# Extra tensor-engine warm-up matmuls before the second half's centering and before the first half's output matmuls, with the GPSIMD table builds reordered

A Trainium2 kernel in raw Bass, reviewed for correctness before it was run.

## The reference

~~~python
import numpy as np
import jax
import jax.numpy as jnp
def _softmax(x, axis=-1):
    return jax.nn.softmax(x, axis=axis)
def _gelu(x):
    return jax.nn.gelu(x, approximate=True)
def _silu(x):
    return jax.nn.silu(x)
def _sigmoid(x):
    return jax.nn.sigmoid(x)
def _layernorm(x, axis=-1, eps=1e-05):
    m = jnp.mean(x, axis=axis, keepdims=True)
    v = jnp.var(x, axis=axis, keepdims=True)
    return (x - m) / jnp.sqrt(v + eps)
def _scatter_add(tgt, idx, src, axis=0):
    return tgt.at[idx].add(src)
def _segment_sum(src, seg, n):
    return jax.ops.segment_sum(src, seg, n)
kernel_name = 'mk_conv_preact_d1_conv_nchw384_r4_08fc31'
def setup_inputs(seed: int=0):
    np.random.seed(seed)
    _w = jnp.asarray
    def _rec_inputs():
        import jax
        import jax.numpy as jnp
        _gk = jax.random.key(seed)
        x = -0.0002221 + 1 * jax.random.normal(jax.random.fold_in(_gk, 1), (16, 96, 16, 16), jnp.float32)
        return x
    x = _rec_inputs()
    def _L0_conv_setup():
        import jax, jax.numpy as jnp
        import numpy as np
        BANDLIMIT = 0.5
        STEP_SCALE = 1.0
        LN_EPS = 1e-05
        def _layernorm(x, g, b):
            mu = jnp.mean(x, axis=-1, keepdims=True)
            xc = x - mu
            inv = jax.lax.rsqrt(jnp.mean(xc * xc, axis=-1, keepdims=True) + LN_EPS)
            return xc * inv * g + b
        key = jax.random.key(seed)
        ks = jax.random.split(key, 12)
        B, C, H, W = (16, 96, 16, 16)
        P = 48
        x = jax.random.normal(ks[0], (B, C, H, W), dtype=jnp.float32)
        ln1_g = 1.0 + 0.1 * jax.random.normal(ks[1], (C,), dtype=jnp.float32)
        ln1_b = 0.1 * jax.random.normal(ks[2], (C,), dtype=jnp.float32)
        lam_re = -(0.3 + jax.random.uniform(ks[3], (P,), dtype=jnp.float32))
        lam_im = jnp.pi * jnp.arange(P, dtype=jnp.float32)
        Lambda = jnp.stack([lam_re, lam_im], axis=-1)
        Bmat = jax.random.normal(ks[4], (P, C, 2), dtype=jnp.float32) / np.sqrt(C)
        Cmat = jax.random.normal(ks[5], (C, P, 2), dtype=jnp.float32) / np.sqrt(P)
        D = jax.random.normal(ks[6], (C,), dtype=jnp.float32)
        log_step = jax.random.uniform(ks[7], (P,), dtype=jnp.float32, minval=float(np.log(0.001)), maxval=float(np.log(0.1)))
        ln2_g = 1.0 + 0.1 * jax.random.normal(ks[8], (C,), dtype=jnp.float32)
        ln2_b = 0.1 * jax.random.normal(ks[9], (C,), dtype=jnp.float32)
        W_enc = jax.random.normal(ks[10], (2 * C, C), dtype=jnp.float32) / np.sqrt(C)
        W_dec = jax.random.normal(ks[11], (C, C), dtype=jnp.float32) / np.sqrt(C)
        return {'x': x, 'ln1_g': ln1_g, 'ln1_b': ln1_b, 'Lambda': Lambda, 'Bmat': Bmat, 'Cmat': Cmat, 'D': D, 'log_step': log_step, 'ln2_g': ln2_g, 'ln2_b': ln2_b, 'W_enc': W_enc, 'W_dec': W_dec}
    _L0_conv_all = _L0_conv_setup()
    _L0_conv_in = {k: v for k, v in _L0_conv_all.items() if k in ('ln1_g', 'ln1_b', 'Lambda', 'Bmat', 'Cmat', 'D', 'log_step', 'ln2_g', 'ln2_b', 'W_enc', 'W_dec')}
    del _L0_conv_all
    return {'x': x, 'L0_conv_ln1_g': _L0_conv_in['ln1_g'], 'L0_conv_ln1_b': _L0_conv_in['ln1_b'], 'L0_conv_Lambda': _L0_conv_in['Lambda'], 'L0_conv_Bmat': _L0_conv_in['Bmat'], 'L0_conv_Cmat': _L0_conv_in['Cmat'], 'L0_conv_D': _L0_conv_in['D'], 'L0_conv_log_step': _L0_conv_in['log_step'], 'L0_conv_ln2_g': _L0_conv_in['ln2_g'], 'L0_conv_ln2_b': _L0_conv_in['ln2_b'], 'L0_conv_W_enc': _L0_conv_in['W_enc'], 'L0_conv_W_dec': _L0_conv_in['W_dec']}
def reference(x, L0_conv_ln1_g, L0_conv_ln1_b, L0_conv_Lambda, L0_conv_Bmat, L0_conv_Cmat, L0_conv_D, L0_conv_log_step, L0_conv_ln2_g, L0_conv_ln2_b, L0_conv_W_enc, L0_conv_W_dec):
    import jax
    import jax.numpy as jnp
    def _L0_conv_ref(x, ln1_g, ln1_b, Lambda, Bmat, Cmat, D, log_step, ln2_g, ln2_b, W_enc, W_dec):
        import jax, jax.numpy as jnp
        import numpy as np
        BANDLIMIT = 0.5
        STEP_SCALE = 1.0
        LN_EPS = 1e-05
        def _layernorm(x, g, b):
            mu = jnp.mean(x, axis=-1, keepdims=True)
            xc = x - mu
            inv = jax.lax.rsqrt(jnp.mean(xc * xc, axis=-1, keepdims=True) + LN_EPS)
            return xc * inv * g + b
        Bsz, C, H, W = x.shape
        u = x.reshape(Bsz, C, H * W).transpose(0, 2, 1)
        fx = _layernorm(u, ln1_g, ln1_b)
        res = fx
        lam = Lambda[..., 0] + 1j * Lambda[..., 1]
        Bc = Bmat[..., 0] + 1j * Bmat[..., 1]
        Cc = Cmat[..., 0] + 1j * Cmat[..., 1]
        step = STEP_SCALE * jnp.exp(log_step)
        freqs = step / STEP_SCALE * jnp.abs(Lambda[..., 1]) / (2.0 * jnp.pi)
        mask = (freqs < BANDLIMIT * 0.5).astype(Cc.dtype)
        Cc = Cc * mask
        lam_bar = jnp.exp(lam * step)
        B_bar = ((lam_bar - 1.0) / lam)[:, None] * Bc
        Bu = jnp.einsum('ph,blh->blp', B_bar, fx.astype(B_bar.dtype))
        lam_el = jnp.broadcast_to(lam_bar, Bu.shape)
        def binop(a, b):
            return (a[0] * b[0], b[0] * a[1] + b[1])
        _, xs = jax.lax.associative_scan(binop, (lam_el, Bu), axis=1)
        y = 2.0 * jnp.real(jnp.einsum('hp,blp->blh', Cc, xs)) + D * fx
        y = jax.nn.gelu(y, approximate=False) + res
        fy = _layernorm(y, ln2_g, ln2_b)
        z = fy @ W_enc.T
        z1, z2 = jnp.split(z, 2, axis=-1)
        z = z1 * jax.nn.gelu(z2, approximate=False)
        y = z @ W_dec.T + fy
        return y.transpose(0, 2, 1).reshape(Bsz, C, H, W)
    def _gn(v, G=32, eps=1e-05):
        B_, C_, H_, W_ = v.shape
        g = v.reshape(B_, G, C_ // G, H_, W_)
        m = jnp.mean(g, axis=(2, 3, 4), keepdims=True)
        s = jnp.var(g, axis=(2, 3, 4), keepdims=True)
        return ((g - m) / jnp.sqrt(s + eps)).reshape(v.shape)
    def _ln_c(v, eps=1e-06):
        m = jnp.mean(v, axis=1, keepdims=True)
        s = jnp.var(v, axis=1, keepdims=True)
        return (v - m) / jnp.sqrt(s + eps)
    def _ln_t(v, eps=1e-05):
        m = jnp.mean(v, axis=-1, keepdims=True)
        s = jnp.var(v, axis=-1, keepdims=True)
        return (v - m) / jnp.sqrt(s + eps)
    def _to_tokens(v):
        B_, C_, H_, W_ = v.shape
        return v.reshape(B_, C_, H_ * W_).transpose(0, 2, 1)
    def _from_tokens(t, like):
        B_, C_, H_, W_ = like.shape
        return t.transpose(0, 2, 1).reshape(B_, C_, H_, W_)
    x = x + _L0_conv_ref(_gn(x), L0_conv_ln1_g, L0_conv_ln1_b, L0_conv_Lambda, L0_conv_Bmat, L0_conv_Cmat, L0_conv_D, L0_conv_log_step, L0_conv_ln2_g, L0_conv_ln2_b, L0_conv_W_enc, L0_conv_W_dec)
    return x
_drawn_inputs = setup_inputs
def setup_inputs(seed=0):
    import zlib
    import numpy as np
    out = dict(_drawn_inputs(seed))
    spreads = {}
    factors = {}
    for name, (base, spread) in spreads.items():
        noise = np.random.default_rng([zlib.crc32(name.encode()), seed]).standard_normal(out[name].shape)
        drawn = base * np.exp(spread * noise) if base else spread * noise
        out[name] = jnp.asarray(drawn.astype(out[name].dtype))
    for name, factor in factors.items():
        out[name] = (out[name] * factor).astype(out[name].dtype)
    return out
~~~

## The kernel before

This version passed the check below.

Parts that the change does not touch are left out, as marked.

~~~python
from contextlib import ExitStack
import concourse.bass as bass
from concourse import mybir
import numpy as np
ALU = mybir.AluOpType
ACT = mybir.ActivationFunctionType
F32 = mybir.dt.float32
BF16 = mybir.dt.bfloat16
I32 = mybir.dt.int32
B, C, L = 16, 96, 256
P2 = 96
T = 8
NA = L // T
HB = B // 2
HC = HB * L
RC = HB * NA
TILE = 512
NT = HC // TILE
RT = TILE // RC
CH = 128
NCH = HC // CH
QROW = 8
QSTRIP = 32
LOADS = ((0, 2), (2, 4), (4, 8), (8, 12), (12, 16))
WARM = (10, 2, 14)
WARM_N = 256
FIRST_PM = 4
GROUP = 3
NGRP = GROUP * L
GN_EPS = 1e-5
LN_EPS = 1e-5
POWERS = list(range(T + 1)) + [2 * T, 4 * T, 8 * T, 16 * T]
NK = len(POWERS)
K16 = POWERS.index(2 * T)
NX = 6
NDBL = 4
TWO_PI_HI = 6.28125
TWO_PI_MID = 0.0019340515136718750
TWO_PI_LO = 2 * np.pi - TWO_PI_HI - TWO_PI_MID
PI_BELOW = 3.1415925
ROUND = 1.5 * 2.0 ** 23
RSQRT_SEED = float(0x5F1FFFF9)
RSQRT_SCALE = 64.0 / 9.0
(LR, LI, LS, RHO, NRHO, G1, B1, DD, G2, B2, KV) = range(11)
NS = KV + NK
(M_NM, M_GD, M_GV, M_P, M_ID, M_SW, M_B, M_BS, M_C, M_CS, M_B1, M_WD, M_WE) = [96 * i for i in range(13)]
M_Z = M_WE + 192
ZW = QROW - 1 + QSTRIP
NM = M_Z + ZW
N_EARLY = M_SW
def s5_block(nc, x, small, mats, mask_in, out):
    ctx = ExitStack()
    with ctx:
        def sb(name, shape, dt=F32):
            return ctx.enter_context(nc.sbuf_tensor(name, shape, dt))
        def sem(name):
            return ctx.enter_context(nc.semaphore(name))
        xs = sb("xs", [C, B, L])
        gl = sb("gl", [C, 2, HC])
        xc = sb("xc", [C, 2, HC])
        sq = sb("sq", [C, 2, HC])
        fx = sb("fx", [C + 1, 2, HC])
        w = sb("w", [P2, 2, HC])
        y2 = sb("y2", [C, 2, HC])
        fy = sb("fy", [C, 2, HC])
        res = sb("res", [C, 2, HC])
        Z = sb("Z", [P2, 2, HB, NA])
        zz, gz, ost = w, y2, sq
        sm = sb("sm", [96, NS])
        mt = sb("mt", [96, NM])
        rotT = sb("rotT", [96, T, 96])
        rotX = sb("rotX", [96, 2, NX, 96])
        bst = sb("bst", [96, C + 1])
        bt1 = sb("bt1", [96, C])
        um = sb("um", [C + 1, T, 96])
        yl = sb("yl", [96, 2, T, 96])
        dm = sb("dm", [96, 96])
        wm = sb("wm", [96, WARM_N])
        pm = sb("pm", [96, B, 96])
        bcm = sb("bcm", [128, NCH, 96], BF16)
        cmask = sb("cmask", [128, NCH + 2])
        vecs = sb("vecs", [96, 3])
        db = sb("db", [96, 1])
        tb = sb("tb", [96, 20, NK])
        sc = sb("sc", [96, 21])
        st = sb("st", [C, B, 6])
        gn = sb("gn", [C, 2, 7, HB])
        (G_VAR, G_T, G_U, G_MINUS, G_SCALE, G_SHIFT, G_BIAS) = range(7)
        gdev = sb("gdev", [C, 2, HB, 2])
        rs = sb("rs", [128, 2, 4, CH])
        upper = sb("upper", [128, 2, CH], BF16)
        parts = sb("parts", [128, 2, CH], BF16)
        ps = ctx.enter_context(nc.psum_tensor("ps", [128, 8, TILE], F32))
        in_small, in_early, in_mats, in_mask = sem("in_small"), sem("in_early"), sem("in_mats"), sem("in_mask")
        in_x = [sem(f"in_x{k}") for k in range(len(LOADS))]
        norm_steps = sem("norm_steps")
        par_steps = sem("par_steps")
        pool_chain = sem("pool_chain")
        wm_ready = sem("wm_ready")
        angles_ready = sem("angles_ready")
        sines_ready = sem("sines_ready")
        cos_ready = sem("cos_ready")
        rotcos_ready = sem("rotcos_ready")
        rot_ready = sem("rot_ready")
        bst_ready = sem("bst_ready")
        umat_done = sem("umat_done")
        um_ready = sem("um_ready")
        tables_ready = sem("tables_ready")
        rotx_ready = sem("rotx_ready")
        yl_ready = sem("yl_ready")
        dm_ready = sem("dm_ready")
        bcm_ready = sem("bcm_ready")
        vecs_done = sem("vecs_done")
        vecs_ready = sem("vecs_ready")
        ones_ready = sem("ones_ready")
        gn_stats = sem("gn_stats")
        gn_mean = sem("gn_mean")
        gn_dev = sem("gn_dev")
        gn_var = sem("gn_var")
        gn_shift = sem("gn_shift")
        bias_done = sem("bias_done")
        bias_ready = sem("bias_ready")
        pm_ready = sem("pm_ready")
        centered = [sem("centered1"), sem("centered2")]
        squared = [sem("squared1"), sem("squared2")]
        taken = [sem("taken1"), sem("taken2")]
        variance = [sem("variance1"), sem("variance2")]
        var_read = sem("var_read")
        inv_ready = [sem("inv_ready1"), sem("inv_ready2")]
        inv_bcast = [sem("inv_bcast1"), sem("inv_bcast2")]
        fx_ready = sem("fx_ready")
        fy_ready = sem("fy_ready")
        u_done = sem("u_done")
        w_first = sem("w_first")
        w_local = [sem("w_local_a"), sem("w_local_b")]
        z_sum = sem("z_sum")
        z_seed = sem("z_seed")
        z_ready = sem("z_ready")
        y_done = sem("y_done")
        gl_ready = sem("gl_ready")
        y2_pool = sem("y2_pool")
        y2_vec = sem("y2_vec")
        enc_done = sem("enc_done")
        gz_ready = sem("gz_ready")
        zz_ready = sem("zz_ready")
        dec_done = sem("dec_done")
        res_ready = sem("res_ready")
        out_ready = sem("out_ready")
        stored = sem("stored")
        def bank(H, i):
            return ps[:, 4 * H + i, :]
        def cols(t, H, i, p=96):
            return t[0:p, H, TILE * i:TILE * (i + 1)]
        def rcols(t, H, b, p=96):
            return t[0:p, H, RC * b:RC * (b + 1)]
        def pair(t, j):
            return t.rearrange("c (b x) -> c b x", b=RT)[:, :, CH // RT * j:CH // RT * (j + 1)]
        def s(c, n=1):
            return sm[:, c:c + n]
        def m(c, n=96):
            return mt[:, c:c + n]
        (ANG, XK, NRND, RED, EXM, TMP, SIN, SH, SH2, CM1, COS, SSG, NSS, RK, RSIN, CU, SU, XCO, XSI,
         RSSG) = range(20)
        (STEP, Y1, TH, RE, EXP, REC, NEG, T1, T2, T3, T4, CRE, CIM, DEN, ABSI, MASK, MR, MI, EXP1, REC1, POS) = range(21)
        def tbl(k, n=NK, at=0):
            return tb[:, k, at:at + n]
        def scol(k):
            return sc[:, k:k + 1]
        Z1 = {(0, 0): (0, 0), (0, 1): (0, 2), (0, 2): (1, 1), (0, 3): (1, 3)} | {(1, i): (1, i) for i in range(NT)}
        Z2 = {(0, 0): (0, 1), (0, 1): (0, 3), (0, 2): (1, 2), (0, 3): (1, 0),
              (1, 0): (0, 0), (1, 1): (0, 2), (1, 2): (0, 1), (1, 3): (0, 3)}
        ZD = {(0, 0): (0, 0), (0, 1): (0, 2), (0, 2): (0, 1), (0, 3): (0, 3)} | {(1, i): (1, i) for i in range(NT)}
        block = ctx.enter_context(nc.Block())
        @block.sync
        def _(sp):
            for k, (first, last) in enumerate(LOADS):
                if last == B:
                    sp.dma_start(mt[:, N_EARLY:], mats[:, N_EARLY:]).then_inc(in_mats, 16)
                sp.dma_start(xs[:, first:last, :], x[:, first:last, :]).then_inc(in_x[k], 16)
            for n in range(2 * NT):
                H, i = divmod(n, NT)
                sp.wait_ge(out_ready, n + 1)
                sp.dma_start(out[:, 2 * n:2 * n + 2, :],
                             cols(ost, H, i).rearrange("c (n l) -> c n l", l=L)).then_inc(stored, 16)
            sp.wait_ge(stored, 16 * 2 * NT)
        @block.gpsimd
        def _(pool):
            n = [0]
            def chain(ins):
                n[0] += 1
                ins.then_inc(pool_chain, 1)
            def settle():
                pool.wait_ge(pool_chain, n[0])
            nc.gpsimd.memset(fx[96:97, :, :], 1.0).then_inc(ones_ready, 1)
            nc.gpsimd.memset(Z[:, :, :, 0:1], 0.0).then_inc(ones_ready, 1)
            pool.wait_ge(cos_ready, 1)
            nc.gpsimd.tensor_tensor(
                rotT[:, :, :], m(M_ID).unsqueeze(1).broadcast_to([96, T, 96]),
                tbl(COS, T).unsqueeze(2).broadcast_to([96, T, 96]), ALU.mult).then_inc(rotcos_ready, 1)
            pool.wait_ge(in_mats, 16)
            def combine(dst, mat_a, ca, mat_b, cb, n_mats):
                def mat(c):
                    return m(c).unsqueeze(1).broadcast_to([96, n_mats, 96])
                def coef(c):
                    return c.unsqueeze(2).broadcast_to([96, n_mats, 96])
                chain(nc.gpsimd.tensor_tensor(dst[:, 0], mat(mat_a), coef(ca), ALU.mult))
                chain(nc.gpsimd.tensor_tensor(dst[:, 1], mat(mat_b), coef(cb), ALU.mult))
                settle()
                return nc.gpsimd.tensor_tensor(dst[:, 0], dst[:, 0], dst[:, 1], ALU.add)
            def second_input(H):
                yv = y2[:, H, :].rearrange("c (m b) -> c b m", b=T)
                for i in (0, 2):
                    pool.wait_ge(gl_ready, NT * H + i + 1)
                    nc.gpsimd.tensor_tensor(
                        yv[:, RT * i:RT * (i + 1), :], cols(gl, H, i).rearrange("c (b m) -> c b m", b=RT),
                        cols(fx, H, i).rearrange("c (b m) -> c b m", b=RT), ALU.add).then_inc(y2_pool, 1)
            def residual(H):
                for i in range(NT):
                    pool.wait_ge(fy_ready, NT * H + i + 1)
                    nc.gpsimd.tensor_tensor(
                        cols(res, H, i), cols(fy, H, i),
                        xs[:, HB * H + 2 * i:HB * H + 2 * i + 2, :].rearrange("c n l -> c (n l)"),
                        ALU.add).then_inc(res_ready, 1)
            pool.wait_ge(tables_ready, 1)
            combine(yl, M_C, tbl(CU, T), M_CS, tbl(SU, T), T).then_inc(yl_ready, 1)
            combine(rotX, M_ID, tbl(XCO, NX), M_SW, tbl(XSI, NX), NX).then_inc(rotx_ready, 1)
            pool.wait_ge(yl_ready, 1)
            nc.gpsimd.tensor_tensor(yl[:, 1], yl[:, 0], tbl(RK, T).unsqueeze(2).broadcast_to([96, T, 96]),
                                    ALU.mult).then_inc(yl_ready, 1)
            for H in range(2):
                second_input(H)
                if H:
                    residual(0)
            residual(1)
        @block.scalar
        def _(act):
            act.dma_start(sm[:, :], small).then_inc(in_small, 16)
            act.dma_start(mt[:, 0:N_EARLY], mats[:, 0:N_EARLY]).then_inc(in_early, 16)
            act.dma_start(cmask[:, :], mask_in).then_inc(in_mask, 16)
            act.wait_ge(in_mask, 16)
            nc.scalar.activation(bcm[:, :, :], cmask[:, 0:NCH].unsqueeze(2).broadcast_to([128, NCH, 96]),
                                 ACT.Copy).then_inc(bcm_ready, 1)
            act.wait_ge(angles_ready, 1)
            nc.scalar.activation(tbl(SIN), tbl(RED), ACT.Sin).then_inc(sines_ready, 1)
            nc.scalar.activation(tbl(SH), tbl(RED), ACT.Sin, scale=0.5).then_inc(sines_ready, 1)
            def group_bias(H):
                act.wait_ge(bias_done, H + 1)
                nc.scalar.activation(gn[:, H, G_BIAS, 0:HB], bank(1, 2 * H + 1)[0:96, 2 * HB:3 * HB],
                                     ACT.Copy).then_inc(bias_ready, 1)
            def evacuate_batch(H, n, t, func, ready):
                act.wait_ge(centered[0], HB * H + 2 * (n // 2) + 2)
                if n == 0:
                    act.wait_ge(bias_ready, H + 1)
                nc.scalar.activation(
                    t[:, H, :].rearrange("c (b n a) -> c n b a", b=T, n=HB)[:, n],
                    bank(H, n // 2)[0:96, L * (n % 2):L * (n % 2 + 1)].rearrange("c (a b) -> c b a", b=T),
                    func, bias=gn[:, H, G_BIAS, n:n + 1]).then_inc(ready, 1)
            def centered_values(H, first, last):
                for n in range(first, last):
                    evacuate_batch(H, n, xc, ACT.Identity, taken[0])
            def squares(H, first, last):
                for n in range(first, last):
                    evacuate_batch(H, n, sq, ACT.Square, squared[0])
            def evacuate(H):
                act.wait_ge(vecs_ready, 1)
                for i in range(NT):
                    act.wait_ge(centered[1], NT * H + i + 1)
                    nc.scalar.activation(cols(sq, H, i), bank(H, i)[0:96, :], ACT.Square,
                                         bias=vecs[:, 2:3]).then_inc(squared[1], 1)
                    nc.scalar.activation(cols(xc, H, i), bank(H, i)[0:96, :], ACT.Identity,
                                         bias=vecs[:, 2:3]).then_inc(taken[1], 1)
            def first_state(H):
                act.wait_ge(u_done, NT * H + 1)
                nc.scalar.activation(rcols(w, H, 0), bank(H, 0)[0:96, 0:RC], ACT.Copy).then_inc(w_first, 1)
            def seed(H):
                act.wait_ge(z_sum, (1 + NDBL) * H + 1)
                nc.scalar.activation(
                    Z[:, H, :, 1:], bank(H, NT - 1)[0:96, 0:RC].rearrange("p (n a) -> p n a", a=NA)[:, :, 1:],
                    ACT.Copy).then_inc(z_seed, 1)
            def gelu_y(H):
                for i in range(NT):
                    act.wait_ge(y_done, NT * H + i + 1)
                    nc.scalar.activation(cols(gl, H, i), bank(H, i)[0:96, :], ACT.Gelu,
                                         bias=db[:, 0:1]).then_inc(gl_ready, 1)
            def gelu_z(H, i):
                act.wait_ge(enc_done, NT * H + i + 1)
                nc.scalar.activation(cols(gz, H, i), bank(*Z2[H, i])[0:96, :], ACT.Gelu,
                                     bias=vecs[:, 1:2]).then_inc(gz_ready, 1)
            group_bias(0)
            squares(0, 0, 2)
            centered_values(0, 0, 2)
            squares(0, 2, HB)
            centered_values(0, 2, HB)
            group_bias(1)
            squares(1, 0, 2)
            centered_values(1, 0, 2)
            squares(1, 2, 6)
            act.wait_ge(umat_done, 1)
            nc.scalar.activation(um[:, 0:5, :], bank(0, 2)[0:97, 0:480].rearrange("c (b j) -> c b j", j=96),
                                 ACT.Copy).then_inc(um_ready, 1)
            nc.scalar.activation(um[:, 5:8, :], bank(0, 3)[0:97, 0:288].rearrange("c (b j) -> c b j", j=96),
                                 ACT.Copy).then_inc(um_ready, 1)
            squares(1, 6, HB)
            centered_values(1, 2, HB)
            act.wait_ge(ones_ready, 2)
            first_state(0)
            act.wait_ge(vecs_done, 1)
            nc.scalar.activation(vecs[:, :], bank(1, 1)[0:96, 0:3], ACT.Copy).then_inc(vecs_ready, 1)
            seed(0)
            first_state(1)
            gelu_y(0)
            seed(1)
            evacuate(0)
            gelu_y(1)
            gelu_z(0, 0)
            evacuate(1)
            for i in range(1, NT):
                gelu_z(0, i)
            for i in range(NT):
                gelu_z(1, i)
        @block.tensor
        def _(pe):
            def mm(o, lhsT, rhs, start=True, stop=True):
                return nc.tensor.matmul(o, lhsT, rhs, start=start, stop=stop)
            def group_mean(H):
                pe.wait_ge(gn_stats, HB * (H + 1))
                mm(bank(1, 2 * H)[0:96, 0:2 * HB].rearrange("c (n e) -> c n e", e=2), m(M_NM),
                   st[:, HB * H:HB * (H + 1), 1:5:3]).then_inc(gn_mean, 1)
            def group_variance(H):
                var = bank(1, 2 * H + 1)[0:96, 0:2 * HB].rearrange("c (n e) -> c n e", e=2)
                mm(var, m(M_GV), st[:, HB * H:HB * (H + 1), 2:6:3], stop=False)
                pe.wait_ge(gn_dev, H + 1)
                mm(var, m(M_GD), gdev[:, H], start=False).then_inc(gn_var, 1)
            def group_bias(H):
                pe.wait_ge(gn_shift, H + 1)
                mm(bank(1, 2 * H + 1)[0:96, 2 * HB:3 * HB], m(M_P), gn[:, H, G_SHIFT, 0:HB]).then_inc(bias_done, 1)
            def warm_up(count, free):
                for _ in range(count):
                    mm(free[0:96, 0:96], m(M_P), m(M_P))
            def center_batch(H, n):
                pe.wait_ge(pm_ready, HB * H + n + 1)
                mm(bank(H, n // 2)[0:96, L * (n % 2):L * (n % 2 + 1)], pm[:, HB * H + n, :],
                   xs[:, HB * H + n, :]).then_inc(centered[0], 1)
            def center(H, i):
                mm(bank(H, i)[0:96, :], m(M_P), cols(y2, H, i)).then_inc(centered[1], 1)
            def variances(k, H, i):
                if i == 0:
                    pe.wait_ge(taken[k], NT * H + 1 if k else HB * H + 2)
                pe.wait_ge(squared[k], NT * H + i + 1 if k else HB * H + 2 * (i + 1))
                for g in range(NT):
                    tokens = cols(sq, H, i)[:, CH * g:CH * (g + 1)] if k else pair(cols(sq, H, g), i)
                    strip = bank(H, 0)[QSTRIP * g:QSTRIP * (g + 1), 0:CH]
                    last = mm(strip if k else strip.rearrange("c (b x) -> c b x", b=RT),
                              m(M_Z + QROW - 1 - i, QSTRIP), tokens, start=(i == 0), stop=(i == NT - 1))
                if i == NT - 1:
                    last.then_inc(variance[k], 1)
            def broadcast(k, H):
                pe.wait_ge(inv_ready[k], H + 1)
                for i in range(NT):
                    if k == 0:
                        pe.wait_ge(taken[0], HB * H + 2 * (i + 1))
                        if H == 0 and i >= 2:
                            pe.wait_ge(um_ready, i - 1)
                        if H == 1 and i == 1:
                            pe.wait_ge(vecs_ready, 1)
                    else:
                        pe.wait_ge(taken[1], NT * H + i + 1)
                    for j in range(NT):
                        if k == 0:
                            last = mm(pair(bank(H, i)[0:96, :], j), bcm[:, NT * j + i, :],
                                      parts[:, H, :].rearrange("c (b x) -> c b x", b=RT))
                        else:
                            last = mm(bank(H, i)[0:96, CH * j:CH * (j + 1)], bcm[:, NT * i + j, :], parts[:, H, :])
                    last.then_inc(inv_bcast[k], 1)
            def inputs(H, i):
                pe.wait_ge(fx_ready, NT * H + i + 1)
                for j in range(RT):
                    b = RT * i + j
                    last = mm(bank(H, i)[0:96, RC * j:RC * (j + 1)], um[:, b, :], rcols(fx, H, b, 97))
                last.then_inc(u_done, 1)
            def seed_sum(H):
                pe.wait_ge(w_local[H], T - 1)
                pe.wait_ge(rotx_ready, 1)
                w7 = rcols(w, H, T - 1).rearrange("p (n a) -> p n a", a=NA)
                o = bank(H, NT - 1)[0:96, 0:RC].rearrange("p (n a) -> p n a", a=NA)
                mm(o[:, :, 1:], rotX[:, 0, 0, :], w7[:, :, 0:NA - 1], stop=False)
                mm(o[:, :, 2:], rotX[:, 0, 1, :], w7[:, :, 0:NA - 2], start=False).then_inc(z_sum, 1)
            def doubling(H, k):
                d = 2 ** (k + 1)
                pe.wait_ge(z_seed, H + 1)
                if k:
                    pe.wait_ge(z_ready, NDBL * H + k)
                o = bank(H, NT - 1)[0:96, 0:RC].rearrange("p (n a) -> p n a", a=NA)
                mm(o[:, :, d:], rotX[:, 0, 2 + k, :], Z[:, H, :, 0:NA - d]).then_inc(z_sum, 1)
            def direct(H, i):
                if i < NT - 1:
                    pe.wait_ge(w_local[H], RT * (i + 1) - 1)
                else:
                    pe.wait_ge(z_ready, NDBL * (H + 1))
                mm(bank(H, i)[0:96, :], dm[:, :], cols(fx, H, i), stop=False)
            def local_outputs(H, i):
                for j in range(RT):
                    b = RT * i + j
                    if b:
                        pe.wait_ge(w_local[H], b)
                    mm(bank(H, i)[0:96, RC * j:RC * (j + 1)], yl[:, 0, b, :], rcols(w, H, b),
                       start=False, stop=False)
            def carried_outputs(H, i):
                pe.wait_ge(z_ready, NDBL * (H + 1))
                for j in range(RT):
                    last = mm(bank(H, i)[0:96, RC * j:RC * (j + 1)], yl[:, 1, RT * i + j, :],
                              Z[:, H].rearrange("p n a -> p (n a)"), start=False, stop=(j == RT - 1))
                last.then_inc(y_done, 1)
            def encode(H, i):
                if H == 0:
                    pe.wait_ge(fy_ready, (2, 4, 4, 4)[i])
                    if i == 2:
                        pe.wait_ge(taken[1], NT + 3)
                    if i == 3:
                        pe.wait_ge(taken[1], 2 * NT)
                        pe.wait_ge(var_read, 4)
                else:
                    pe.wait_ge(fy_ready, NT + i + 1)
                    pe.wait_ge(out_ready, (1, 2, 3, 4)[i])
                mm(bank(*Z1[H, i])[0:96, :], m(M_WE), cols(fy, H, i))
                mm(bank(*Z2[H, i])[0:96, :], m(M_WE + 96), cols(fy, H, i)).then_inc(enc_done, 1)
            def decode(H, i):
                pe.wait_ge(zz_ready, NT * H + i + 1)
                mm(bank(*ZD[H, i])[0:96, :], m(M_WD), cols(zz, H, i)).then_inc(dec_done, 1)
            pe.wait_ge(wm_ready, 1)
            for _ in range(WARM[0]):
                mm(bank(0, 3)[0:96, 0:WARM_N], wm[:, 0:96], wm[:, :])
            pe.wait_ge(in_early, 16)
            group_mean(0)
            warm_up(WARM[1], bank(0, 3))
            group_variance(0)
            warm_up(WARM[2], bank(0, 3))
            center_batch(0, 0)
            center_batch(0, 1)
            group_bias(0)
            for n in range(2, HB):
                if n == 6:
                    group_mean(1)
                center_batch(0, n)
            group_variance(1)
            pe.wait_ge(in_mats, 16)
            for i in range(NT):
                variances(0, 0, i)
            center_batch(1, 0)
            group_bias(1)
            center_batch(1, 1)
            for i in range(1, NT):
                if i == NT - 1:
                    pe.wait_ge(bias_ready, 2)
                center_batch(1, 2 * i)
                center_batch(1, 2 * i + 1)
            variances(0, 1, 0)
            variances(0, 1, 1)
            pe.wait_ge(taken[0], HB)
            pe.wait_ge(bst_ready, 1)
            pe.wait_ge(rot_ready, T)
            mm(bank(0, 2)[0:97, 0:480], bst[:, :], rotT[:, 0:5, :])
            mm(bank(0, 3)[0:97, 0:288], bst[:, :], rotT[:, 5:8, :]).then_inc(umat_done, 1)
            pe.wait_ge(bcm_ready, 1)
            broadcast(0, 0)
            pe.wait_ge(ones_ready, 1)
            for i in range(NT):
                if i < 2:
                    variances(0, 1, i + 2)
                inputs(0, i)
            pe.wait_ge(taken[0], HB + 4)
            mm(bank(1, 1)[0:96, 0:1], m(M_WE), s(B2))
            mm(bank(1, 1)[0:96, 1:2], m(M_WE + 96), s(B2))
            mm(bank(1, 1)[0:96, 2:3], m(M_P), s(B1)).then_inc(vecs_done, 1)
            pe.wait_ge(dm_ready, 1)
            pe.wait_ge(yl_ready, 1)
            for i in range(NT - 1):
                direct(0, i)
                local_outputs(0, i)
            seed_sum(0)
            broadcast(0, 1)
            for i in range(NT):
                inputs(1, i)
                doubling(0, i)
            direct(0, NT - 1)
            local_outputs(0, NT - 1)
            pe.wait_ge(yl_ready, 2)
            for i in range(NT):
                carried_outputs(0, i)
            seed_sum(1)
            for i in range(NT - 1):
                direct(1, i)
                local_outputs(1, i)
            pe.wait_ge(y2_pool, 2)
            pe.wait_ge(y2_vec, 2)
            for i in range(NT):
                center(0, i)
                doubling(1, i)
            for i in range(NT):
                variances(1, 0, i)
            direct(1, NT - 1)
            local_outputs(1, NT - 1)
            for i in range(NT):
                carried_outputs(1, i)
            broadcast(1, 0)
            encode(0, 0)
            pe.wait_ge(y2_pool, 4)
            pe.wait_ge(y2_vec, 4)
            for i in range(NT):
                center(1, i)
            encode(0, 1)
            for i in range(NT):
                variances(1, 1, i)
            encode(0, 2)
            decode(0, 0)
            encode(0, 3)
            decode(0, 1)
            decode(0, 2)
            decode(0, 3)
            broadcast(1, 1)
            encode(1, 0)
            encode(1, 1)
            encode(1, 2)
            decode(1, 0)
            encode(1, 3)
            decode(1, 1)
            decode(1, 2)
            decode(1, 3)
        @block.vector
        def _(dve):
            def stt(o, a, sca, b, op0, op1):
                return nc.vector.scalar_tensor_tensor(out=o, in0=a, scalar=sca, in1=b, op0=op0, op1=op1)
            def scaled(o, a, s1, s2, op0, op1=None):
                if s2 is None:
                    return nc.vector.tensor_scalar(o, a, s1, None, op0)
                return nc.vector.tensor_scalar(o, a, s1, s2, op0, op1)
            class Steps:
                def __init__(self, done):
                    self.done, self.count = done, 0
                def add(self, ins):
                    self.count += 1
                    ins.then_inc(self.done, 1)
                def settle(self):
                    dve.wait_ge(self.done, self.count)
                def next_stt(self, *a):
                    self.settle()
                    self.add(stt(*a))
                def next_ts(self, *a):
                    self.settle()
                    self.add(scaled(*a))
                def next_tt(self, *a):
                    self.settle()
                    self.add(nc.vector.tensor_tensor(*a))
            norm, par = Steps(norm_steps), Steps(par_steps)
            def expm1(p, y, arg):
                par.next_ts(y, arg, 1 / 128, -80 / 128, ALU.mult, ALU.max)
                yield
                par.next_ts(p, y, 1 / 120, None, ALU.mult)
                yield
                for c in (1 / 24, 1 / 6, 1 / 2, 1.0):
                    par.next_stt(p, p, c, y, ALU.add, ALU.mult)
                    yield
                for _ in range(7):
                    par.next_stt(p, p, 2.0, p, ALU.add, ALU.mult)
                    yield
            def parameters():
                par.next_stt(scol(REC), s(LS), -1.0, s(LS), ALU.mult, ALU.max)
                yield
                yield from expm1(scol(EXP), scol(Y1), scol(REC))
                par.next_ts(scol(EXP1), scol(EXP), 1.0, None, ALU.add)
                par.add(scaled(scol(NEG), s(LS), 0.0, None, ALU.is_lt))
                par.add(scaled(scol(POS), s(LS), 0.0, None, ALU.is_ge))
                yield
                par.settle()
                par.add(nc.vector.reciprocal(scol(REC1), scol(EXP1)))
                yield
                par.next_tt(scol(T4), scol(REC1), scol(NEG), ALU.mult)
                yield
                par.next_stt(scol(STEP), scol(EXP1), scol(POS), scol(T4), ALU.mult, ALU.add)
                yield
                par.next_tt(scol(TH), s(LI), scol(STEP), ALU.mult)
                par.add(nc.vector.tensor_tensor(scol(RE), s(LR), scol(STEP), ALU.mult))
                yield
                par.next_ts(tbl(ANG), s(KV, NK), scol(TH), None, ALU.mult)
                par.add(scaled(tbl(XK), s(KV, NK), scol(RE), None, ALU.mult))
                yield
                par.next_ts(tbl(NRND), tbl(ANG), 1 / (2 * np.pi), ROUND, ALU.mult, ALU.add)
                yield
                par.next_ts(tbl(NRND), tbl(NRND), -ROUND, None, ALU.add)
                yield
                for part in (TWO_PI_HI, TWO_PI_MID, TWO_PI_LO):
                    par.next_stt(tbl(ANG), tbl(NRND), -float(part), tbl(ANG), ALU.mult, ALU.add)
                    yield
                par.settle()
                scaled(tbl(RED), tbl(ANG), PI_BELOW, -PI_BELOW, ALU.min, ALU.max).then_inc(angles_ready, 1)
                yield
                yield from expm1(tbl(EXM), tbl(TMP), tbl(XK))
                dve.wait_ge(sines_ready, 2)
                par.next_tt(tbl(SH2), tbl(SH), tbl(SH), ALU.mult)
                par.add(scaled(tbl(NSS), tbl(SIN), s(RHO), None, ALU.mult))
                par.add(scaled(tbl(RK), tbl(EXM), 1.0, None, ALU.add))
                yield
                par.next_ts(tbl(CM1), tbl(SH2), -2.0, None, ALU.mult)
                par.add(nc.vector.tensor_tensor(tbl(RSIN), tbl(RK), tbl(SIN), ALU.mult))
                par.add(nc.vector.tensor_tensor(scol(T2), s(LR), s(LR), ALU.mult))
                yield
                par.settle()
                scaled(tbl(COS), tbl(CM1), 1.0, None, ALU.add).then_inc(cos_ready, 1)
                par.add(nc.vector.tensor_tensor(scol(T3), tbl(RSIN, 1, 1), s(LI), ALU.mult))
                par.add(stt(scol(DEN), s(LI), s(LI), scol(T2), ALU.mult, ALU.add))
# ... lines 611 to 636 left out
                for b in range(T):
                    stt(rotT[:, b, :], m(M_SW), tbl(NSS, 1, b), rotT[:, b, :],
                        ALU.mult, ALU.add).then_inc(rot_ready, 1)
                    yield
            def output_tables():
# ... lines 642 to 654 left out
                yield
                for dst, unit in ((XCO, COS), (XSI, SSG)):
                    par.add(stt(tbl(dst, 1, 0), tbl(unit, 1, T), tbl(RK, 1, 1), tbl(RK, 1, 0),
                                ALU.mult, ALU.mult))
# ... lines 659 to 664 left out
                yield
                scaled(dm[:, :], m(M_ID), s(DD), None, ALU.mult).then_inc(dm_ready, 1)
                yield
            input_steps, output_steps = parameters(), output_tables()
# ... lines 669 to 761 left out
            def finish(H, i):
                dve.wait_ge(dec_done, NT * H + i + 1)
                dve.wait_ge(res_ready, NT * H + i + 1)
                stt(cols(ost, H, i), bank(*ZD[H, i])[0:96, :], s(B2), cols(res, H, i),
                    ALU.add, ALU.add).then_inc(out_ready, 1)
            nc.vector.memset(wm[:, :], 1.0).then_inc(wm_ready, 1)
            dve.wait_ge(in_small, 16)
            parameter_steps(6)
# ... lines 770 to 860 left out
def kernel(x, L0_conv_ln1_g, L0_conv_ln1_b, L0_conv_Lambda, L0_conv_Bmat, L0_conv_Cmat, L0_conv_D,
# ... lines 862 to 869 left out
    powers = np.tile(np.array(POWERS, np.float32), (96, 1))
# ... lines 871 to 877 left out
    mats = np.concatenate([minus_mean, means_weight, var_weight, center, eye, swap, b_own, b_swapped, c_own, c_swapped,
                           np.tile(b1, (96, 1)), wd.T, we.T, z], 1)
# ... lines 880 to 886 left out
    aps = {k: nc.dram_tensor(k, a.shape, mybir.dt.from_np(a.dtype), kind="ExternalInput").ap()
           for k, a in arrays.items()}
    out = nc.dram_tensor("out_dram", (B, C, L), F32, kind="ExternalOutput").ap()
# ... lines 890 to 894 left out
~~~

## The change

The change keeps the PE array busy at two points where it would otherwise idle and fall back to its slow clock. Seven dummy matmuls on the constant tile `wm` run before the second half's centering, and four run before the wait on `dm_ready` and `yl_ready`. Both bursts write throwaway results into bank (1, 0), which later start=True matmuls overwrite. On GPSIMD the rotation matrices `rotX` are now built before the output matrices `yl`.

~~~diff
--- before.py
+++ after.py
@@ -21,9 +21,9 @@
 NCH = HC // CH
 QROW = 8
 QSTRIP = 32
 LOADS = ((0, 2), (2, 4), (4, 8), (8, 12), (12, 16))
-WARM = (10, 2, 14)
+WARM = (10, 2, 14, 7, 4)
 WARM_N = 256
 FIRST_PM = 4
 GROUP = 3
 NGRP = GROUP * L
@@ -221,10 +221,10 @@
                         cols(res, H, i), cols(fy, H, i),
                         xs[:, HB * H + 2 * i:HB * H + 2 * i + 2, :].rearrange("c n l -> c (n l)"),
                         ALU.add).then_inc(res_ready, 1)
             pool.wait_ge(tables_ready, 1)
+            combine(rotX, M_ID, tbl(XCO, NX), M_SW, tbl(XSI, NX), NX).then_inc(rotx_ready, 1)
             combine(yl, M_C, tbl(CU, T), M_CS, tbl(SU, T), T).then_inc(yl_ready, 1)
-            combine(rotX, M_ID, tbl(XCO, NX), M_SW, tbl(XSI, NX), NX).then_inc(rotx_ready, 1)
             pool.wait_ge(yl_ready, 1)
             nc.gpsimd.tensor_tensor(yl[:, 1], yl[:, 0], tbl(RK, T).unsqueeze(2).broadcast_to([96, T, 96]),
                                     ALU.mult).then_inc(yl_ready, 1)
             for H in range(2):
@@ -445,8 +445,10 @@
             group_variance(1)
             pe.wait_ge(in_mats, 16)
             for i in range(NT):
                 variances(0, 0, i)
+            for _ in range(WARM[3]):
+                mm(bank(1, 0)[0:96, 0:WARM_N], wm[:, 0:96], wm[:, :])
             center_batch(1, 0)
             group_bias(1)
             center_batch(1, 1)
             for i in range(1, NT):
@@ -471,8 +473,10 @@
             pe.wait_ge(taken[0], HB + 4)
             mm(bank(1, 1)[0:96, 0:1], m(M_WE), s(B2))
             mm(bank(1, 1)[0:96, 1:2], m(M_WE + 96), s(B2))
             mm(bank(1, 1)[0:96, 2:3], m(M_P), s(B1)).then_inc(vecs_done, 1)
+            for _ in range(WARM[4]):
+                mm(bank(1, 0)[0:96, 0:WARM_N], wm[:, 0:96], wm[:, :])
             pe.wait_ge(dm_ready, 1)
             pe.wait_ge(yl_ready, 1)
             for i in range(NT - 1):
                 direct(0, i)
~~~

## The check

The check is the build for the chip, then a run in the instruction-level simulator with its race detector on. The run must end, and the outputs must be finite and agree with the reference within bounds. The ways it can end:

A. it passes
B. a data race: two accesses to the same memory (SBUF, PSUM or DRAM) that nothing orders, a PSUM bank conflict among them
C. a semaphore race: a wait that different increments can meet, or an increment or clear that is not ordered with a wait and can change what the wait sees
D. deadlock or hang: instructions wait on each other for ever, whether the build finds the cycle, the simulator stops, or the run times out
E. NaN or inf turns up in an output or on the way
F. wrong values: finite, but they differ from the reference by more than the check allows
G. a read of memory that was never written or still holds another tile's data, or an access out of bounds
H. the build refuses the kernel: no space, an operand or instruction that the hardware rules do not allow, or a check of the builder such as low-precision accumulation
I. the chip stops the program with an error

## The review, before the run

**GPSIMD reorder.** Both `combine` calls sit behind `pool.wait_ge(tables_ready, 1)` and `in_mats`. No other cross-engine wait separated them before, so `rotX` inputs are no less ordered than they were.
- `pool_chain` reaches 2 and then 4, and each `settle()` waits for its own count.
- `yl[:, 1]` is still written after `pool.wait_ge(yl_ready, 1)`, so the final add has finished reading `dst[:, 1]`.
- PE waits on `rotx_ready` 1 and on `yl_ready` 1 and 2. The totals are unchanged and no cycle appears.

**Operands of the new matmuls.** `wm` is [96, 256] fp32, written once by the visible DVE memset, and PE waits on `wm_ready` at its start. The output is 96 x 256 fp32, which fits in one bank. The two new `WARM` entries are indexed as 3 and 4.

**First burst, bank (1, 0), before `center_batch(1, 0)`.** The previous content is `group_mean(0)` in columns 0:16, read by DVE.
- PE has already waited on `gn_dev` 1, `gn_shift` 1 and `pm_ready` 8. The shift needs the mean, so those reads should be complete.
- `variances(0, 0, i)` uses bank (0, 0), and `group_mean(1)` and `group_variance(1)` use banks (1, 2) and (1, 3).
- `center_batch(1, 0)` then overwrites columns 0:256 with start=True on the same engine. This looks safe.

**Second burst, bank (1, 0), after the `vecs` matmuls.** Here the bank is not obviously free. `variances(0, 1, i)` has H = 1, and its output is `bank(H, 0)[QSTRIP * g:QSTRIP * (g + 1), 0:CH]`. That is bank (1, 0), partitions 0:128, columns 0:128.
- i = 0 and 1 run before `broadcast(0, 0)`. i = 2 and 3 run inside the `inputs(0, i)` loop, and the last raises `variance[0]` to 2.
- DVE must then read this PSUM strip for the second half's inverse square root. Only after that does it raise `inv_ready[0]` to 2, which `broadcast(0, 1)` waits for.
- The burst writes `bank(1, 0)[0:96, 0:256]`, covering three quarters of the variance strips, and it comes long before `broadcast(0, 1)`.

Between `variances(0, 1, 3)` and the burst, PE waits only on `fx_ready` 2, 3 and 4 and on `taken[0]` 12.
- `taken[0]` comes from ACT and shows that two more centered batches were evacuated. It says nothing about the DVE read.
- `fx_ready` comes from DVE and covers the read only if DVE reads the strip before it finishes the fourth `fx` block. DVE cannot pass `variance[0]` 2 before `fx_ready` 1, because PE runs `inputs(0, 0)` ahead of `variances(0, 1, 3)`.
- The natural DVE order is the four `fx` blocks, then the second inverse, then the recurrence. In that order nothing orders the read with the burst.
- The `dm_ready` and `yl_ready` waits come after the burst, so they cannot help.

The kernel already has a signal for this hazard. `encode(0, 3)` writes bank (1, 0) through `Z2` and first does `pe.wait_ge(var_read, 4)`. The same guard here would apparently be `var_read` 2, and it is absent.

If the burst lands first, DVE reads 96.0 (a sum of 96 products of ones) in place of the variances, giving finite but wrong values. If the read lands first, the numbers survive but the pair is still unordered, and the race detector should report it. The PSUM skill page also makes a PE write beside a DVE read in one bank and quadrant an error.

**Other users of bank (1, 0).** ACT's reads of batches (1, 0) and (1, 1) are closed by `taken[0]` HB + 2 inside `variances(0, 1, 0)`. The strips' accumulation group is closed before the burst, so clearing its written bits does no harm.

**Least trust:** the second burst against the DVE read of the second half's first-norm variance. The hidden DVE order could rescue it if the read precedes the last `fx` block.

A 0.27, B 0.63, C 0.01, D 0.01, E 0.01, F 0.05, G 0.01, H 0.01, I 0.00

Forecast: B.

## The result

The version failed with a data race.

~~~text
PsumBankConflict: PSUM bank conflict (core 0): DVE READ(ps) and the earlier PE WRITE(ps) both use PSUM bank 4, partitions 0-31, and nothing orders them: the earlier instruction is PE instruction #121 and engine DVE is only synchronized with PE instructions through #111. Two engines may not access one 2048-byte PSUM bank within the same 32-partition quadrant at the same time, reads included and whether or not their bytes overlap (here partitions 0-95 on PE and 0-127 on DVE): the bank is one single-ported RAM per partition and the hardware does not arbitrate. On trn2 the NEFF runs to completion and NRT reports TRAINIUM_NC_ERROR_TYPE_PSUM_COLLISION (NRT_EXEC_COMPLETED_WITH_ERR, code 1004), a colliding read can return corrupted data and a colliding Activation or DVE write is mostly dropped; measured for every pairing of a PE write, an Activation read or write and a DVE read or write in one block, clean across quadrants and across banks. Order the two with a semaphore wait, or put them on different banks. (neuron-cc's scheduler fences such pairs, in a pass concourse does not run; Tile serializes the accesses to each PSUM bank.)
Prior Instruction I-446 :  PE Matmult out=[dt.float32@ps_set+2048:[[4096, 96], [1, 256]]] in=[dt.float32@wm_set:[[256, 96], [1, 256]], dt.float32@wm_set:[[256, 96], [1, 96]]] start_tensor_calc=True stop_tensor_calc=True tile_size=(128, 128) tile_position=(0, 0) 
Current Instruction I-1018 : DVE TensorScalarPtr wait:S[variance1]>=2 out=[dt.float32@rs_set+640:[[1024, 128], [1, 128]]] in=[dt.float32@ps_set+2048:[[4096, 128], [1, 128]], 0.07407407407407407, 0.0000711111111111111] op0=AluOpType.mult reverse0=False op1=AluOpType.add reverse1=False apply_transpose=False is_tensor_scalar_addr=False is_scalar_tensor_tensor=False is_tensor_tensor_scan=False negate_second_output=False  update:S[var_read]++1
~~~

## The repair

A later version passed the same check. Against the failing version:

~~~diff
--- before.py
+++ after.py
@@ -468,20 +468,21 @@
             pe.wait_ge(ones_ready, 1)
             for i in range(NT):
                 if i < 2:
                     variances(0, 1, i + 2)
                 inputs(0, i)
             pe.wait_ge(taken[0], HB + 4)
             mm(bank(1, 1)[0:96, 0:1], m(M_WE), s(B2))
             mm(bank(1, 1)[0:96, 1:2], m(M_WE + 96), s(B2))
             mm(bank(1, 1)[0:96, 2:3], m(M_P), s(B1)).then_inc(vecs_done, 1)
+            pe.wait_ge(taken[0], 2 * HB)
             for _ in range(WARM[4]):
-                mm(bank(1, 0)[0:96, 0:WARM_N], wm[:, 0:96], wm[:, :])
+                mm(bank(1, 2)[0:96, 0:WARM_N], wm[:, 0:96], wm[:, :])
             pe.wait_ge(dm_ready, 1)
             pe.wait_ge(yl_ready, 1)
             for i in range(NT - 1):
                 direct(0, i)
                 local_outputs(0, i)
             seed_sum(0)
             broadcast(0, 1)
             for i in range(NT):
                 inputs(1, i)
~~~

## Why

**The fault.** The second burst, `for _ in range(WARM[4])`, writes `bank(1, 0)[0:96, 0:WARM_N]` while that bank still holds variances that DVE has yet to read.

`bank(H, i)` is `ps[:, 4 * H + i, :]`, so bank (1, 0) is the message's PSUM bank 4. The printed offset 2048 agrees, since 2048 = 4 x 512 fp32 elements. `variances(0, 1, i)` accumulates into `bank(H, 0)[QSTRIP * g:QSTRIP * (g + 1), 0:CH]`, which is the same bank on partitions 0-127 and columns 0-127. Its last trip, i = 3, raises `variance[0]` to 2.

The DVE instruction in the message waits for `variance1` >= 2, reads those 128 x 128 values into `rs` and raises `var_read`. It depends on PE's last variance matmul. PE needs something back from it before the bank can be reused.

After `variances(0, 1, 3)` PE runs `inputs(0, 1)`, `inputs(0, 2)`, `inputs(0, 3)`, the three `vecs` matmuls and then the burst. Its waits on that stretch are `fx_ready` 2, 3 and 4 and `taken[0]` HB + 4 = 12. `taken[0]` comes from ACT. The `fx_ready` waits evidently did not cover the DVE read either, because the detector found no order. The waits on `dm_ready` and `yl_ready` come after the burst.

**Which burst.** The first burst precedes `variances(0, 1, i)` in PE's program, so a DVE instruction that waits for `variance1` >= 2 is ordered behind it. Counting matmuls only, from 1, the first burst is 58-64, `variances(0, 1, 3)` ends at 109, `inputs(0, 1)` ends at 111 and the second burst is 119-122. On that count #121 is its third matmul. If the tool also numbers other instructions, the trip may differ, but the burst does not.

In the version before, the next PE write to bank (1, 0) was in `broadcast(0, 1)`, behind `pe.wait_ge(inv_ready[k], H + 1)`. The burst moved a write ahead of that wait.

In the failing run the matmul came earlier than the read. The product of two tiles of ones over 96 partitions is 96.0, so partitions 0-95 would have given DVE 96.0 in place of variances. The run stopped before any output could show that.

**The repair.** Moving the destination to `bank(1, 2)` removes the named pair: the burst no longer touches bank 4, whose next PE write is again the guarded `broadcast(0, 1)`.

The added `pe.wait_ge(taken[0], 2 * HB)` is needed for the new bank. `center_batch` puts batches 4 and 5 of the second half in bank (1, 2), and ACT reads them for `squares` and `centered_values`. The old wait for 12 covers the first half's eight batches plus batches 0-3 only. Batches 4 and 5 are counts 13 and 14, so 14 would be enough by reading and 16 is wider. The new bank without the wait would leave ACT's `centered_values` reads of batches 4 and 5 unordered; its `squares` reads of them are already covered by the `squared[0]` wait in `variances(0, 1, 2)` (by the printed lines; not run). Afterwards the same engine overwrites the bank in `broadcast(0, 1)`.

Both lines are a real cure: the later version passed with the race detector on. The first burst and the GPSIMD reorder stand unchanged in that version, so neither is a fault of its own under this check.

**Not settled.** The DVE lines that would show where the read stands among the `fx` blocks are left out. Keeping bank (1, 0) behind a wait for `var_read` 2 looks possible but was not run. No timing is shown, so what the burst gains, or the extra wait costs, is unknown.

## On a chip

It can fail there too, depending on timing: a read that finishes before the burst starts is unharmed. The PSUM page of the Trainium skill says that a TensorE write and a VectorE access in one bank and quadrant at the same time raise an error, and that the colliding read can return wrong data. By the code, a burst that finishes before the read would leave 96.0 where variances belong, so the values would be wrong with no collision at all.

## The review in hindsight

The review forecast B and named the exact pair. The deciding step was to ask who still owed a read of the bank that the burst overwrites: it matched `variances(0, 1, i)` to bank (1, 0) through H = 1. It then listed every PE wait between `variances(0, 1, 3)` and the burst and asked what each one proves: `taken[0]` comes from ACT, `fx_ready` could cover the read only by a hidden order in DVE, and `dm_ready` and `yl_ready` stand too late.

The comparison with `pe.wait_ge(var_read, 4)` in `encode(0, 3)` gave support from the kernel itself. The review treated the two bursts separately and cleared the first one and the GPSIMD reorder, which the later version bears out. Its doubt about the DVE order was fair, since those lines are left out. The repair chose another bank and an ACT wait rather than the suggested `var_read` guard; the repair removes the need for the missing order, and the guard, which was not run, would supply it.

## What to carry to other kernels

A dummy matmul is a real PSUM write: before inserting one, find what its bank holds at that point in the program and every engine that still has to read it. For each such reader, look for a wait ahead of the write that cannot be met until the read has finished, raised by the reader itself or by work ordered behind the read; a wait that does not depend on the read, or one placed after the write, does not order the two. Check by whole bank and 32-partition quadrant, and redo the check when the scratch bank changes, as the repair did by pairing the new bank with a wait on its own reader.
